# Raw Bass gated cross-attention and spiking FFN block: five hand-synchronised engine streams, split-bf16 scores and a slot-pipelined second stage

A Trainium2 kernel in raw Bass, reviewed for correctness before it was run.

## The reference

~~~python
import numpy as np
import jax
import jax.numpy as jnp
def _softmax(x, axis=-1):
    return jax.nn.softmax(x, axis=axis)
def _gelu(x):
    return jax.nn.gelu(x, approximate=True)
def _silu(x):
    return jax.nn.silu(x)
def _sigmoid(x):
    return jax.nn.sigmoid(x)
def _layernorm(x, axis=-1, eps=1e-05):
    m = jnp.mean(x, axis=axis, keepdims=True)
    v = jnp.var(x, axis=axis, keepdims=True)
    return (x - m) / jnp.sqrt(v + eps)
def _scatter_add(tgt, idx, src, axis=0):
    return tgt.at[idx].add(src)
def _segment_sum(src, seg, n):
    return jax.ops.segment_sum(src, seg, n)
kernel_name = 'mk_flamingo_gated_d1_seqx_r8_dca19f'
def setup_inputs(seed: int=0):
    np.random.seed(seed)
    _w = jnp.asarray
    def _rec_inputs():
        import jax
        import jax.numpy as jnp
        _rk = jax.random.key(seed)
        x = -0.0002928 + 1 * jax.random.normal(jax.random.fold_in(_rk, 1), (32, 128, 128), jnp.float32)
        _lenS = 128 - jax.random.randint(jax.random.fold_in(_rk, 7), (32,), 0, max(1, 128 // 4) + 1, jnp.int32)
        _lenS2 = 128 - jax.random.randint(jax.random.fold_in(_rk, 8), (32,), 0, max(1, 128 // 4) + 1, jnp.int32)
        _ctx_1024P = jax.random.normal(jax.random.fold_in(_rk, 11), (32, 16, 128), jnp.float32)
        _ctx_1024c = jax.random.dirichlet(jax.random.fold_in(_rk, 511), 0.3 * jnp.ones((16,), jnp.float32), (32, 128))
        _ctx_1024t = jnp.einsum('bsk,bkd->bsd', _ctx_1024c, _ctx_1024P)
        _ctx_1024t = _ctx_1024t * jax.lax.rsqrt(jnp.mean(jnp.square(_ctx_1024t)) + 1e-12) * 0.953939
        ctx_1024 = -1.39393e-06 + 0.999914 * (_ctx_1024t + 0.3 * jax.random.normal(jax.random.fold_in(_rk, 611), (32, 128, 128), jnp.float32))
        _g = jax.random.normal(jax.random.fold_in(_rk, 9001), (2, 1), jnp.float32)
        _g = jnp.sign(_g) * jnp.maximum(jnp.abs(_g), 1.0) + (_g == 0) * 1.0
        g_xattn = _g[0]
        g_ffn = _g[1]
        return (x, ctx_1024, g_xattn, g_ffn)
    x, ctx_1024, g_xattn, g_ffn = _rec_inputs()
    def _L0_xattn_setup():
        import jax, jax.numpy as jnp
        import numpy as np
        import math
        N_HEAD = 16
        key = jax.random.key(seed)
        ks = jax.random.split(key, 11)
        B, T, D = (2, 256, 128)
        s = 0.02
        return {'q': jax.random.normal(ks[0], (B, T, D), jnp.float32), 'k': jax.random.normal(ks[1], (B, T, D), jnp.float32), 'v': jax.random.normal(ks[2], (B, T, D), jnp.float32), 'Wq': jax.random.normal(ks[3], (D, D), jnp.float32) * s, 'bq': jax.random.normal(ks[4], (D,), jnp.float32) * s, 'Wk': jax.random.normal(ks[5], (D, D), jnp.float32) * s, 'bk': jax.random.normal(ks[6], (D,), jnp.float32) * s, 'Wv': jax.random.normal(ks[7], (D, D), jnp.float32) * s, 'bv': jax.random.normal(ks[8], (D,), jnp.float32) * s, 'Wc': jax.random.normal(ks[9], (D, D), jnp.float32) * s, 'bc': jax.random.normal(ks[10], (D,), jnp.float32) * s}
    _L0_xattn_all = _L0_xattn_setup()
    _L0_xattn_in = {k: v for k, v in _L0_xattn_all.items() if k in ('Wq', 'bq', 'Wk', 'bk', 'Wv', 'bv', 'Wc', 'bc')}
    del _L0_xattn_all
    def _L0_ffn_setup():
        import jax, jax.numpy as jnp
        import numpy as np
        import math
        BETA = 0.9
        THRESHOLD = 1.0
        NUM_STEPS = 5
        ALPHA = 2.0
        @jax.custom_vjp
        def spike_fn(u):
            return (u > 0).astype(u.dtype)
        def _spike_fwd(u):
            return (spike_fn(u), u)
        def _spike_bwd(u, g):
            s = jnp.pi / 2.0 * ALPHA * u
            return (g * (ALPHA / 2.0) / (1.0 + s * s),)
        spike_fn.defvjp(_spike_fwd, _spike_bwd)
        key = jax.random.key(seed)
        k1, k2, k3 = jax.random.split(key, 3)
        n_embd = 128
        x = jax.random.normal(k1, (4, 256, n_embd), dtype=jnp.float32)
        W_fc = jax.random.normal(k2, (4 * n_embd, n_embd), dtype=jnp.float32) / math.sqrt(n_embd)
        W_proj = jax.random.normal(k3, (n_embd, 4 * n_embd), dtype=jnp.float32) / math.sqrt(4 * n_embd)
        return {'x': x, 'W_fc': W_fc, 'W_proj': W_proj}
    _L0_ffn_all = _L0_ffn_setup()
    _L0_ffn_in = {k: v for k, v in _L0_ffn_all.items() if k in ('W_fc', 'W_proj')}
    del _L0_ffn_all
    return {'x': x, 'ctx_1024': ctx_1024, 'g_xattn': g_xattn, 'g_ffn': g_ffn, 'L0_xattn_Wq': _L0_xattn_in['Wq'], 'L0_xattn_bq': _L0_xattn_in['bq'], 'L0_xattn_Wk': _L0_xattn_in['Wk'], 'L0_xattn_bk': _L0_xattn_in['bk'], 'L0_xattn_Wv': _L0_xattn_in['Wv'], 'L0_xattn_bv': _L0_xattn_in['bv'], 'L0_xattn_Wc': _L0_xattn_in['Wc'], 'L0_xattn_bc': _L0_xattn_in['bc'], 'L0_ffn_W_fc': _L0_ffn_in['W_fc'], 'L0_ffn_W_proj': _L0_ffn_in['W_proj']}
def reference(x, ctx_1024, g_xattn, g_ffn, L0_xattn_Wq, L0_xattn_bq, L0_xattn_Wk, L0_xattn_bk, L0_xattn_Wv, L0_xattn_bv, L0_xattn_Wc, L0_xattn_bc, L0_ffn_W_fc, L0_ffn_W_proj):
    import jax
    import jax.numpy as jnp
    def _L0_xattn_ref(q, k, v, Wq, bq, Wk, bk, Wv, bv, Wc, bc):
        import jax, jax.numpy as jnp
        import numpy as np
        import math
        N_HEAD = 16
        B, T, D = q.shape
        H = N_HEAD
        nd = D // H
        def proj(x, W, b):
            y = x @ W.T + b
            return y.reshape(B, T, H, nd).transpose(0, 2, 1, 3)
        qh = proj(q, Wq, bq)
        kh = proj(k, Wk, bk)
        vh = proj(v, Wv, bv)
        z = jnp.einsum('bhqd,bhkd->bhqk', qh, kh) / math.sqrt(nd)
        mask = jnp.tril(jnp.ones((T, T), dtype=bool))
        z = jnp.where(mask, z, -jnp.inf)
        attn = jax.nn.softmax(z, axis=-2)
        out = jnp.einsum('bhqk,bhkd->bhqd', attn, vh)
        out = out.transpose(0, 2, 1, 3).reshape(B, T, D)
        return out @ Wc.T + bc
    def _L0_ffn_ref(x, W_fc, W_proj):
        import jax, jax.numpy as jnp
        import numpy as np
        import math
        BETA = 0.9
        THRESHOLD = 1.0
        NUM_STEPS = 5
        ALPHA = 2.0
        @jax.custom_vjp
        def spike_fn(u):
            return (u > 0).astype(u.dtype)
        def _spike_fwd(u):
            return (spike_fn(u), u)
        def _spike_bwd(u, g):
            s = jnp.pi / 2.0 * ALPHA * u
            return (g * (ALPHA / 2.0) / (1.0 + s * s),)
        spike_fn.defvjp(_spike_fwd, _spike_bwd)
        h = jnp.square(jax.nn.relu(jnp.einsum('bsd,fd->bsf', x, W_fc)))
        y = jnp.einsum('bsf,df->bsd', h, W_proj)
        def step(mem, _):
            reset = jax.lax.stop_gradient(spike_fn(mem - THRESHOLD))
            mem_new = BETA * mem + y - reset * THRESHOLD
            spk = spike_fn(mem_new - THRESHOLD)
            return (mem_new, spk)
        mem0 = jnp.zeros_like(y)
        _, spks = jax.lax.scan(step, mem0, None, length=NUM_STEPS)
        return jnp.sum(spks, axis=0) / NUM_STEPS
    x = x + jnp.tanh(g_xattn[0]) * _L0_xattn_ref(_layernorm(x, axis=-1), ctx_1024, ctx_1024, L0_xattn_Wq, L0_xattn_bq, L0_xattn_Wk, L0_xattn_bk, L0_xattn_Wv, L0_xattn_bv, L0_xattn_Wc, L0_xattn_bc)
    x = x + jnp.tanh(g_ffn[0]) * _L0_ffn_ref(_layernorm(x, axis=-1), L0_ffn_W_fc, L0_ffn_W_proj)
    return x
_drawn_inputs = setup_inputs
def setup_inputs(seed=0):
    import zlib
    import numpy as np
    out = dict(_drawn_inputs(seed))
    spreads = {}
    factors = {'L0_xattn_Wq': 8.0,
     'L0_xattn_bq': 64.0,
     'L0_xattn_Wk': 8.0,
     'L0_xattn_bk': 26.482,
     'L0_xattn_bv': 4.925}
    for name, (base, spread) in spreads.items():
        noise = np.random.default_rng([zlib.crc32(name.encode()), seed]).standard_normal(out[name].shape)
        drawn = base * np.exp(spread * noise) if base else spread * noise
        out[name] = jnp.asarray(drawn.astype(out[name].dtype))
    for name, factor in factors.items():
        out[name] = (out[name] * factor).astype(out[name].dtype)
    return out
~~~

## The kernel

A first version; none has passed the check yet.

The kernel computes the whole gated block in two stages. Stage 1 normalises `x`, projects q, k and v, splits q and k into three bf16 parts and parks the parts in DRAM. Stage 2 runs 38 pipelined slots. It scores each sequence with the nine part products stacked along the contraction, takes the softmax over queries, applies attention and the gate, then runs the squared-ReLU FFN and five spike steps on pairs of sequences. Every cross-engine hand-over and every buffer reuse is guarded by a counting semaphore, and registers carry the counts in the rolled loops.

~~~python
from contextlib import ExitStack
import concourse.bass as bass
from concourse import mybir
ALU = mybir.AluOpType
ACT = mybir.ActivationFunctionType
AX_X = mybir.AxisListType.X
F32 = mybir.dt.float32
BF16 = mybir.dt.bfloat16
B = 32
T = 128
D = 128
H = 16
ND = D // H
FF = 4 * D
EPS = 1e-5
SCALE = float(ND) ** -0.5
MASKED = -1e30
BETA = 0.9
THRESHOLD = 1.0
STEPS = 5
PG = 4
NPG = B // PG
G = 2
NG = B // G
U = 4
J = H // U
PARTS = 3
PAIRS = [(i, j) for i in range(PARTS) for j in range(PARTS)]
ROWS = 96
STACK_INC = 16 * 2 * len(PAIRS)
SPIKE_OPS = 2 + 3 * (STEPS - 1)
VP = T + ND
assert len(PAIRS) * ND <= ROWS
def gated_block_kernel(nc, x, ctxT, g_xattn, g_ffn, WqT, bq, WkT, bk, WvT, bv, WcT, bc, WfcT, WprojT, out):
    with ExitStack() as ctx:
        def sb(name, shape, dt=F32):
            return ctx.enter_context(nc.sbuf_tensor(name, shape, dt))
        def pb(name):
            return ctx.enter_context(nc.psum_tensor(name, [128, 512], F32))
        def sem(name):
            return ctx.enter_context(nc.semaphore(name))
        wq = sb("wq", [D, D])
        wk = sb("wk", [D, D])
        wv = sb("wv", [D, D])
        wc = sb("wc", [D, D])
        wfc = sb("wfc", [D, FF])
        wproj = sb("wproj", [128, FF // 128, D])
        bq_col = sb("bq_col", [D, 1])
        bq_scaled = sb("bq_scaled", [D, 1])
        bk_col = sb("bk_col", [D, 1])
        bv_row = sb("bv_row", [128, D])
        bc_row = sb("bc_row", [128, D])
        gates = sb("gates", [128, 2])
        tanh_gates = sb("tanh_gates", [128, 2])
        spike_gain = sb("spike_gain", [128, 1])
        ident = sb("ident", [128, 128])
        ident_bf = sb("ident_bf", [128, 128], BF16)
        mask = sb("mask", [T, J * T], BF16)
        minus_half = sb("minus_half", [128, PG])
        eps = sb("eps", [128, PG])
        idle = sb("idle", [128, 1])
        x_all = sb("x_all", [T, B, D])
        v_all = sb("v_all", [T, B, D])
        ctx_t = sb("ctx_t", [D, 2, PG * T])
        stats1 = sb("stats1", [T, PG, 6])
        moments1 = sb("moments1", [T, PG, 2])
        var_eps1 = sb("var_eps1", [T, PG])
        rstd1 = sb("rstd1", [T, PG])
        xn1 = sb("xn1", [T, PG, D])
        xn1_t = sb("xn1_t", [D, PG * T])
        q_parts = sb("q_parts", [D, 2, PARTS, PG * T], BF16)
        k_parts = sb("k_parts", [D, 2, PARTS, PG * T], BF16)
        q_full = sb("q_full", [D, 2, PG * T])
        k_full = sb("k_full", [D, 2, PG * T])
        q_rest = sb("q_rest", [D, PG * T])
        k_rest = sb("k_rest", [D, PG * T])
        q_stack = [sb(f"q_stack{i}", [ROWS, H, G * T], BF16) for i in range(2)]
        k_stack = [sb(f"k_stack{i}", [ROWS, H, G * T], BF16) for i in range(2)]
        probs = [sb(f"probs{i}", [T, H, T]) for i in range(2)]
        neg_max = sb("neg_max", [T, 2, H])
        row_sum = sb("row_sum", [T, 2, H])
        inv_sum = sb("inv_sum", [T, H])
        v_pad = [sb(f"v_pad{i}", [T, U * VP]) for i in range(2)]
        attn_t = sb("attn_t", [D, T])
        stats2 = sb("stats2", [T, 6])
        moments2 = sb("moments2", [T, 2])
        var_eps2 = sb("var_eps2", [T, 1])
        rstd2 = sb("rstd2", [T, 1])
        xn2 = sb("xn2", [T, 2, D])
        xn2_t = sb("xn2_t", [D, G * T])
        relu = sb("relu", [128, 2, 2 * G * T])
        hidden = sb("hidden", [128, 2, 2 * G * T])
        y_t = sb("y_t", [D, G * T])
        mem = sb("mem", [D, G * T])
        charge = sb("charge", [D, G * T])
        count = sb("count", [D, G * T], BF16)
        q_dram = nc.dram_tensor("q_dram", [PARTS, D, B * T], BF16).ap()
        k_dram = nc.dram_tensor("k_dram", [PARTS, D, B * T], BF16).ap()
        bank = [pb(f"bank{i}") for i in range(8)]
        k_ps, q_ps, v_ps, t_ps = bank[0:2], bank[2:4], bank[4:6], bank[6:8]
        s_ps = bank[0:4]
        o_ps = bank[4][:, 0:T]
        y_ps = bank[4][:, 128:128 + D]
        tr_ps = bank[5]
        f_ps = bank[6:8]
        count_ps = tr_ps[:, 256:256 + G * D // 2].bitcast(BF16)
        consts_loaded = sem("consts_loaded")
        x_loaded = [sem(f"x_loaded{i}") for i in range(2)]
        ctx_loaded = [sem(f"ctx_loaded{i}") for i in range(2)]
        zeroed = sem("zeroed")
        tables_ready = sem("tables_ready")
        filled = sem("filled")
        gates_ready = sem("gates_ready")
        gates_scaled = sem("gates_scaled")
        bq_ready = sem("bq_ready")
        stats1_done = sem("stats1_done")
        moments1_ready = sem("moments1_ready")
        var_eps1_ready = sem("var_eps1_ready")
        rstd1_ready = sem("rstd1_ready")
        xn1_ready = sem("xn1_ready")
        xn1_turned = sem("xn1_turned")
        xn1_t_ready = sem("xn1_t_ready")
        k_projected = sem("k_projected")
        q_projected = sem("q_projected")
        v_projected = sem("v_projected")
        k_full_ready = sem("k_full_ready")
        q_full_ready = sem("q_full_ready")
        v_ready = sem("v_ready")
        q_rest_ready = sem("q_rest_ready")
        q_mid_ready = sem("q_mid_ready")
        q_split = sem("q_split")
        k_rest_ready = sem("k_rest_ready")
        k_split = sem("k_split")
        parts_stored = [sem(f"parts_stored{i}") for i in range(2)]
        stack_loaded = [sem(f"stack_loaded{i}") for i in range(2)]
        scores_ready = sem("scores_ready")
        max_ready = sem("max_ready")
        exp_done = sem("exp_done")
        inv_ready = sem("inv_ready")
        v_pad_ready = sem("v_pad_ready")
        pv_done = sem("pv_done")
        attn_t_ready = sem("attn_t_ready")
        y_ready = sem("y_ready")
        bias_added = sem("bias_added")
        x2_ready = sem("x2_ready")
        stats2_done = sem("stats2_done")
        moments2_ready = sem("moments2_ready")
        var_eps2_ready = sem("var_eps2_ready")
        rstd2_ready = sem("rstd2_ready")
        xn2_ready = sem("xn2_ready")
        xn2_turned = sem("xn2_turned")
        xn2_t_ready = sem("xn2_t_ready")
        fc_done = sem("fc_done")
        relu_ready = sem("relu_ready")
        hidden_ready = sem("hidden_ready")
        proj_done = sem("proj_done")
        spike_op_done = sem("spike_op_done")
        count_turned = sem("count_turned")
        result_ready = sem("result_ready")
        stored = sem("stored")
        x_tok = x.rearrange("b t d -> t b d")
        out_tok = out.rearrange("b t d -> t b d")
        N_CONSTS = 14
        def stage1(eng, body):
            body(0, 0)
            body(1, 1)
            with eng.Fori(0, (NPG - 4) // 2) as t:
                body(t * 2 + 2, 2)
                body(t * 2 + 3, 3)
            body(NPG - 2, NPG - 2)
            body(NPG - 1, NPG - 1)
        def stage2(eng, body):
            first, last = 8, B + 6
            for s in range(first):
                body(s, s)
            with eng.Fori(0, (B - first) // 4) as t:
                for i in range(4):
                    body(t * 4 + (first + i), first + i)
            for s in range(B, last):
                body(s, s)
        def loads_of(g, p):
            return 16 * (g // 2 + 1) if isinstance(g, int) else (g - p) * 8 + 16
        def stored_before(g, g0):
            return 32 * (g // 2) if isinstance(g, int) else (g - g0 % 2) * 16
        def live(s0):
            odd = s0 % 2 == 1
            return dict(
                scores=s0 < B,
                attend=1 <= s0 <= B,
                turn=2 <= s0 <= B + 1,
                fc=odd and 3 <= s0 <= B + 1,
                proj=not odd and 4 <= s0 <= B + 2,
                spikes_a=odd and 5 <= s0 <= B + 3,
                spikes_b=not odd and 6 <= s0 <= B + 4,
                finish=odd and 7 <= s0 <= B + 5,
            )
        def group_of(s, s0, lag):
            if isinstance(s, int):
                return (s - lag) // 2
            return ((s - s0) // 2) + (s0 - lag) // 2
        def settle(dve):
            dve.memset(idle[:], 0.0)
        block = ctx.enter_context(nc.Block())
        @block.sync
        def _(sp):
            def load(g, g0):
                p = g0 % 2
                if g0 >= 2:
                    sp.wait_ge(moments1_ready, g - 1)
                sp.dma_start(x_all[:, bass.ds(g * PG, PG), :], x_tok[:, bass.ds(g * PG, PG), :]).then_inc(x_loaded[p], 16)
                if g0 >= 2:
                    sp.wait_ge(k_projected, g - 1)
                    sp.wait_ge(v_projected, g - 1)
                sp.dma_start(ctx_t[:, p, :], ctxT[:, bass.ds(g * (PG * T), PG * T)]).then_inc(ctx_loaded[p], 16)
            def keep_parts(g, g0):
                p = g0 % 2
                for parts, dram, split in ((k_parts, k_dram, k_split), (q_parts, q_dram, q_split)):
                    sp.wait_ge(split, g + 1)
                    sp.dma_start(dram[:, :, bass.ds(g * (PG * T), PG * T)].rearrange("s r t -> r s t"),
                                 parts[:, p, :, :]).then_inc(parts_stored[p], 16)
            def stack(g, g0):
                p = g0 % 2
                if g0 >= 2:
                    sp.wait_ge(scores_ready, g * (G * U) - G * U)
                for c, (i, j) in enumerate(PAIRS):
                    rows = slice(c * ND, (c + 1) * ND)
                    for dst, dram, part in ((q_stack, q_dram, i), (k_stack, k_dram, j)):
                        src = dram[part, :, bass.ds(g * (G * T), G * T)].rearrange("(h d) t -> d h t", d=ND)
                        sp.dma_start(dst[p][rows, :, :], src).then_inc(stack_loaded[p], 16)
            load(0, 0)
            load(1, 1)
            def body(g, g0):
                if g0 < NPG - 2:
                    load(g + 2, g0 + 2)
                keep_parts(g, g0)
            stage1(sp, body)
            sp.wait_ge(zeroed, 2)
            for p in range(2):
                sp.wait_ge(parts_stored[p], 16 * NPG)
            for g in range(2):
                stack(g, g)
            def store(f):
                sp.dma_start(out_tok[:, bass.ds(f * G, G), :], x_all[:, bass.ds(f * G, G), :]).then_inc(stored, 16)
            for g in range(2, 4):
                stack(g, g)
            with sp.Fori(0, (NG - 4) // 2) as t:
                for i in range(2):
                    stack(t * 2 + (4 + i), 4 + i)
                    sp.wait_ge(result_ready, t * 2 + (i + 1))
                    store(t * 2 + i)
            for f in range(NG - 4, NG):
                sp.wait_ge(result_ready, f + 1)
                store(f)
            sp.wait_ge(stored, 16 * NG)
        @block.scalar
        def _(act):
            for dst, src in (
                (gates[:, 0:1], g_xattn.partition_broadcast(128)), (gates[:, 1:2], g_ffn.partition_broadcast(128)),
                (wk[:], WkT), (bk_col[:], bk), (wv[:], WvT), (wq[:], WqT), (bq_col[:], bq),
                (bv_row[:], bv.partition_broadcast(128)), (bc_row[:], bc.partition_broadcast(128)),
                (wc[:], WcT), (wfc[:], WfcT),
            ):
                act.dma_start(dst, src).then_inc(consts_loaded, 16)
            act.dma_start(wproj[:], WprojT.rearrange("(c f) d -> f c d", f=128)).then_inc(consts_loaded, 16)
            act.wait_ge(consts_loaded, 16 * 12)
            act.activation(tanh_gates[:], gates[:], ACT.Tanh).then_inc(gates_ready, 1)
            act.mul(bq_scaled[:], bq_col[:], SCALE).then_inc(bq_ready, 1)
            act.wait_ge(bq_ready, 1)
            def turn_evac(g):
                act.wait_ge(xn1_turned, g + 1)
                act.activation(xn1_t[:], t_ps[0][:], ACT.Copy).then_inc(xn1_t_ready, 1)
            turn_evac(0)
            def body(g, g0):
                p = g0 % 2
                act.wait_ge(k_projected, g + 1)
                if g0 >= 2:
                    act.wait_ge(k_split, g - 1)
                    act.wait_ge(parts_stored[p], stored_before(g, g0))
                act.activation(k_full[:, p, :], k_ps[p][:], ACT.Identity, bias=bk_col[:])
                act.activation(k_parts[:, p, 0, :], k_ps[p][:], ACT.Identity, bias=bk_col[:]).then_inc(k_full_ready, 1)
                act.wait_ge(q_projected, g + 1)
                if g0 >= 2:
                    act.wait_ge(q_split, g - 1)
                act.activation(q_full[:, p, :], q_ps[p][:], ACT.Identity, bias=bq_scaled[:], scale=SCALE)
                act.activation(q_parts[:, p, 0, :], q_ps[p][:], ACT.Identity, bias=bq_scaled[:], scale=SCALE).then_inc(q_full_ready, 1)
                if g0 < NPG - 1:
                    turn_evac(g + 1)
            stage1(act, body)
            def slot(s, s0):
                on = live(s0)
                p = s0 % 2
                def exps(u):
                    act.wait_ge(max_ready, s * U + (u + 1))
                    for j in range(J):
                        h = u * J + j
                        e = act.activation(probs[p][:, h, :], s_ps[u][:, j * T:(j + 1) * T], ACT.Exp,
                                           bias=neg_max[:, p, h:h + 1], accum_out=row_sum[:, p, h:h + 1])
                    e.then_inc(exp_done, 1)
                def relus(half):
                    f = group_of(s, s0, 3)
                    act.wait_ge(fc_done, f * 2 + (half + 1))
                    if s0 >= 5:
                        act.wait_ge(hidden_ready, f * 2 + (half - 1))
                    act.activation(relu[:, half, :], f_ps[half][:], ACT.Relu).then_inc(relu_ready, 1)
                if on["scores"]:
                    if s0 >= 2:
                        act.wait_ge(pv_done, s - 1)
                        act.wait_ge(inv_ready, s - 1)
                    exps(0)
                    exps(1)
                    exps(2)
                if on["fc"]:
                    relus(0)
                if on["scores"]:
                    exps(3)
                if on["fc"]:
                    relus(1)
            stage2(act, slot)
        @block.gpsimd
        def _(pool):
            pool.memset(ident[:], 0.0)
            pool.memset(ident_bf[:], 0.0)
            pool.memset(minus_half[:], -0.5)
            pool.memset(eps[:], EPS)
            pool.memset(mask[:], 0.0).then_inc(filled, 1)
            pool.wait_ge(filled, 1)
            for t in (ident, ident_bf):
                pool.affine_select(out=t[:], in_=t[:], compare_op=ALU.not_equal, fill=1.0, base=0,
                                   pattern=[[-1, 128]], channel_multiplier=1)
            mask_v = mask[:].rearrange("p (j q) -> p j q", j=J)
            pool.affine_select(out=mask_v, in_=mask_v, compare_op=ALU.is_ge, fill=MASKED, base=0,
                               pattern=[[0, J], [1, T]], channel_multiplier=-1).then_inc(tables_ready, 1)
            def rstd1_of(g, g0):
                if g0 >= 1:
                    pool.wait_ge(rstd1_ready, g)
                    pool.wait_ge(xn1_ready, g)
                pool.wait_ge(moments1_ready, g + 1)
                pool.tensor_tensor(var_eps1[:], moments1[:, :, 1], eps[:], ALU.add).then_inc(var_eps1_ready, 1)
                pool.wait_ge(var_eps1_ready, g + 1)
                pool.tensor_tensor(rstd1[:], var_eps1[:], minus_half[:], ALU.pow).then_inc(rstd1_ready, 1)
            for t in q_stack:
                pool.memset(t[:].rearrange("r h t -> r (h t)").bitcast(F32), 0.0)
            rstd1_of(0, 0)
            for t in v_pad:
                last = pool.memset(t[:], 0.0)
            last.then_inc(zeroed, 1)
            def body(g, g0):
                p = g0 % 2
                if g0 < NPG - 1:
                    rstd1_of(g + 1, g0 + 1)
                pool.wait_ge(k_full_ready, g + 1)
                if g0 >= 1:
                    pool.wait_ge(k_split, g)
                pool.tensor_tensor(k_rest[:], k_full[:, p, :], k_parts[:, p, 0, :], ALU.subtract)
                pool.tensor_tensor(k_parts[:, p, 1, :], k_full[:, p, :], k_parts[:, p, 0, :], ALU.subtract).then_inc(k_rest_ready, 1)
                pool.wait_ge(k_rest_ready, g + 1)
                pool.tensor_tensor(k_parts[:, p, 2, :], k_rest[:], k_parts[:, p, 1, :], ALU.subtract).then_inc(k_split, 1)
            stage1(pool, body)
            def slot(s, s0):
                on = live(s0)
                if on["scores"]:
                    if s0 == 0:
                        pool.wait_ge(gates_scaled, 2)
                        pool.wait_ge(xn1_ready, NPG)
                    xs = x_all[:, s, :] if isinstance(s, int) else x_all[:, bass.ds(s, 1), :].squeeze(1)
                    pool.tensor_tensor(xs, xs, bc_row[:], ALU.add).then_inc(bias_added, 1)
                if on["fc"]:
                    f = group_of(s, s0, 3)
                    for half in range(2):
                        pool.wait_ge(relu_ready, f * 2 + (half + 1))
                        if s0 >= 5 and half == 0:
                            pool.wait_ge(proj_done, f)
                        pool.tensor_tensor(hidden[:, half, :], relu[:, half, :], relu[:, half, :], ALU.mult)\
                            .then_inc(hidden_ready, 1)
                if on["attend"]:
                    if s0 >= 2:
                        pool.wait_ge(rstd2_ready, s - 1)
                        pool.wait_ge(xn2_ready, s - 1)
                    pool.wait_ge(moments2_ready, s)
                    pool.tensor_tensor(var_eps2[:], moments2[:, 1:2], eps[:, 0:1], ALU.add).then_inc(var_eps2_ready, 1)
                    pool.wait_ge(var_eps2_ready, s)
                    pool.tensor_tensor(rstd2[:], var_eps2[:], minus_half[:, 0:1], ALU.pow).then_inc(rstd2_ready, 1)
            stage2(pool, slot)
        @block.tensor
        def _(pe):
            pe.wait_ge(tables_ready, 1)
            pe.wait_ge(consts_loaded, 16 * 12)
            def turn(g):
                pe.wait_ge(xn1_ready, g + 1)
                for i in range(PG):
                    t = pe.transpose(t_ps[0][:, i * T:(i + 1) * T], xn1[:, i, :], ident[:])
                t.then_inc(xn1_turned, 1)
            turn(0)
            def body(g, g0):
                p = g0 % 2
                pe.wait_ge(ctx_loaded[p], loads_of(g, p))
                if g0 >= 2:
                    pe.wait_ge(k_full_ready, g - 1)
                pe.matmul(k_ps[p][:], wk[:], ctx_t[:, p, :], start=True, stop=True).then_inc(k_projected, 1)
                pe.wait_ge(xn1_t_ready, g + 1)
                if g0 >= 2:
                    pe.wait_ge(q_full_ready, g - 1)
                pe.matmul(q_ps[p][:], wq[:], xn1_t[:], start=True, stop=True).then_inc(q_projected, 1)
                if g0 >= 2:
                    pe.wait_ge(v_ready, g - 1)
                for i in range(PG):
                    m = pe.matmul(v_ps[p][:, i * D:(i + 1) * D], ctx_t[:, p, i * T:(i + 1) * T], wv[:], start=True, stop=True)
                m.then_inc(v_projected, 1)
                if g0 < NPG - 1:
                    turn(g + 1)
            stage1(pe, body)
            pe.wait_ge(zeroed, 2)
            pe.wait_ge(k_full_ready, NPG)
            pe.wait_ge(q_full_ready, NPG)
            pe.wait_ge(v_ready, NPG)
            def slot(s, s0):
                on = live(s0)
                p = s0 % 2
                buf, i = (s0 // G) % 2, s0 % G
                tok = slice(i * T, (i + 1) * T)
                def scores(u):
                    if u == 0 and i == 0:
                        pe.wait_ge(stack_loaded[buf], ((s - s0) // 4 + (s0 // 4 + 1)) * STACK_INC)
                    if s0 >= 1:
                        pe.wait_ge(exp_done, s * U + (u + 1 - U))
                    pe.matmul(s_ps[u][:], ident_bf[:], mask[:], start=True, stop=False)
                    for j in range(J):
                        h = u * J + j
                        m = pe.matmul(s_ps[u][:, j * T:(j + 1) * T], k_stack[buf][:, h, tok], q_stack[buf][:, h, tok],
                                      start=False, stop=(j == J - 1))
                    m.then_inc(scores_ready, 1)
                def attend(u):
                    if u == 0:
                        pe.wait_ge(v_pad_ready, s)
                        if s0 >= 2:
                            pe.wait_ge(x2_ready, s - 1)
                    for j in range(J):
                        m = pe.matmul(o_ps[32 * j:32 * j + 32, :], v_pad[1 - p][:, u * T + 32 * j:u * T + 32 * j + 32],
                                      probs[1 - p][:, u * J + j, :], start=(u == 0), stop=(u == U - 1))
                    if u == U - 1:
                        m.then_inc(pv_done, 1)
                def fc(c):
                    f = group_of(s, s0, 3)
                    if c == 0:
                        pe.wait_ge(xn2_t_ready, f + 1)
                        if s0 >= 5:
                            pe.wait_ge(spike_op_done, f * SPIKE_OPS + (1 - SPIKE_OPS))
                    if c == 2 and s0 >= 5:
                        pe.wait_ge(relu_ready, f * 2)
                    m = pe.matmul(f_ps[c // 2][:, (c % 2) * G * T:(c % 2 + 1) * G * T], wfc[:, c * 128:(c + 1) * 128],
                                  xn2_t[:], start=True, stop=True)
                    if c % 2 == 1:
                        m.then_inc(fc_done, 1)
                def proj(c):
                    f = group_of(s, s0, 4)
                    if c % 2 == 0:
                        pe.wait_ge(hidden_ready, f * 2 + (c // 2 + 1))
                    m = pe.matmul(f_ps[0][:, 0:G * T], wproj[:, c, :], hidden[:, c // 2, (c % 2) * G * T:(c % 2 + 1) * G * T],
                                  start=(c == 0), stop=(c == FF // 128 - 1))
                    if c == FF // 128 - 1:
                        m.then_inc(proj_done, 1)
                if on["scores"]:
                    scores(0)
                    scores(1)
                    scores(2)
                if on["turn"]:
                    pe.wait_ge(xn2_ready, s - 1)
                    if p == 0 and s0 >= 4:
                        pe.wait_ge(xn2_t_ready, group_of(s, s0, 2))
                    if p == 0 and s0 >= 8:
                        pe.wait_ge(result_ready, group_of(s, s0, 6))
                    pe.transpose(tr_ps[:, p * T:(p + 1) * T], xn2[:, p, :], ident[:]).then_inc(xn2_turned, 1)
                if on["attend"]:
                    attend(0)
                    attend(1)
                if on["finish"]:
                    f = group_of(s, s0, 7)
                    pe.wait_ge(spike_op_done, f * SPIKE_OPS + SPIKE_OPS)
                    if s0 <= B + 1:
                        pe.wait_ge(xn2_t_ready, group_of(s, s0, 3) + 1)
                    for k in range(G):
                        m = pe.transpose(count_ps[:, k * D:(k + 1) * D], count[:, k * T:(k + 1) * T], ident_bf[:])
                    m.then_inc(count_turned, 1)
                if on["scores"]:
                    scores(3)
                if on["attend"]:
                    attend(2)
                    attend(3)
                if on["fc"]:
                    fc(0)
                    fc(1)
                    fc(2)
                if on["proj"]:
                    proj(0)
                    proj(1)
                if on["attend"]:
                    pe.wait_ge(attn_t_ready, s)
                    pe.matmul(y_ps, attn_t[:], wc[:], start=True, stop=True).then_inc(y_ready, 1)
                if on["fc"]:
                    fc(3)
                if on["proj"]:
                    proj(2)
                    proj(3)
            stage2(pe, slot)
        @block.vector
        def _(dve):
            def moments_of(g, g0):
                p = g0 % 2
                if g0 >= 1:
                    dve.wait_ge(moments1_ready, g)
                dve.wait_ge(x_loaded[p], loads_of(g, p))
                settle(dve)
                for i in range(PG):
                    st = dve.bn_stats(stats1[:, i, :], x_all[:, bass.ds(g * PG + i, 1), :].squeeze(1)
                                      if not isinstance(g, int) else x_all[:, g * PG + i, :])
                st.then_inc(stats1_done, 1)
                if g0 >= 1:
                    dve.wait_ge(rstd1_ready, g)
                dve.wait_ge(stats1_done, g + 1)
                settle(dve)
                for i in range(PG):
                    ag = dve.bn_aggr(moments1[:, i, :], stats1[:, i, :])
                ag.then_inc(moments1_ready, 1)
            def normalise(g, g0):
                dve.wait_ge(moments1_ready, g + 1)
                dve.wait_ge(rstd1_ready, g + 1)
                if g0 >= 1:
                    dve.wait_ge(xn1_turned, g)
                for i in range(PG):
                    xs = x_all[:, g * PG + i, :] if isinstance(g, int) else x_all[:, bass.ds(g * PG + i, 1), :].squeeze(1)
                    n = dve.tensor_scalar(xn1[:, i, :], xs, moments1[:, i, 0:1], rstd1[:, i:i + 1], ALU.subtract, ALU.mult)
                n.then_inc(xn1_ready, 1)
            for t in k_stack:
                last = dve.memset(t[64:ROWS, :, :].rearrange("r h t -> r (h t)").bitcast(F32), 0.0)
            last.then_inc(zeroed, 1)
            moments_of(0, 0)
            normalise(0, 0)
            dve.wait_ge(consts_loaded, 16 * 12)
            dve.wait_ge(gates_ready, 1)
            dve.tensor_scalar(spike_gain[:], tanh_gates[:, 1:2], 1.0 / STEPS, None, ALU.mult).then_inc(gates_scaled, 1)
            dve.tensor_scalar(bc_row[:], bc_row[:], tanh_gates[:, 0:1], None, ALU.mult).then_inc(gates_scaled, 1)
            bv_b = bv_row[:].unsqueeze(1).to_broadcast([T, PG, D])
            def body(g, g0):
                p = g0 % 2
                if g0 < NPG - 1:
                    moments_of(g + 1, g0 + 1)
                dve.wait_ge(v_projected, g + 1)
                dve.tensor_tensor(v_all[:, bass.ds(g * PG, PG), :], v_ps[p][:].rearrange("p (b d) -> p b d", b=PG), bv_b,
                                  ALU.add).then_inc(v_ready, 1)
                if g0 < NPG - 1:
                    normalise(g + 1, g0 + 1)
                if g0 >= 1:
                    dve.wait_ge(q_split, g)
                dve.wait_ge(q_full_ready, g + 1)
                dve.tensor_tensor(q_rest[:], q_full[:, p, :], q_parts[:, p, 0, :], ALU.subtract).then_inc(q_rest_ready, 1)
                dve.wait_ge(q_rest_ready, g + 1)
                dve.tensor_copy(q_parts[:, p, 1, :], q_rest[:]).then_inc(q_mid_ready, 1)
                dve.wait_ge(q_mid_ready, g + 1)
                dve.tensor_tensor(q_parts[:, p, 2, :], q_rest[:], q_parts[:, p, 1, :], ALU.subtract).then_inc(q_split, 1)
            stage1(dve, body)
            dve.wait_ge(v_ready, NPG)
            dve.wait_ge(zeroed, 2)
            dve.wait_ge(gates_scaled, 2)
            def slot(s, s0):
                on = live(s0)
                p = s0 % 2
                def seq(b):
                    return x_all[:, b, :] if isinstance(b, int) else x_all[:, bass.ds(b, 1), :].squeeze(1)
                def maxes(u):
                    dve.wait_ge(scores_ready, s * U + (u + 1))
                    if u == 0 and s0 >= 2:
                        dve.wait_ge(exp_done, s * U - U)
                    dve.tensor_reduce(neg_max[:, p, u * J:(u + 1) * J], s_ps[u][:].rearrange("p (j q) -> p j q", j=J),
                                      AX_X, ALU.max, negate=True).then_inc(max_ready, 1)
                def spikes(ops):
                    f = group_of(s, s0, 5 if ops[0] == 0 else 6)
                    for n in ops:
                        done = f * SPIKE_OPS
                        if n == 0:
                            dve.wait_ge(proj_done, f + 1)
                            if s0 >= 7:
                                dve.wait_ge(spike_op_done, f * SPIKE_OPS)
                            op = dve.tensor_copy(y_t[:], f_ps[0][:, 0:G * T])
                        else:
                            dve.wait_ge(spike_op_done, done + n)
                            m = y_t if n <= 3 else mem
                            if n == 1:
                                if s0 >= 7:
                                    dve.wait_ge(count_turned, f)
                                op = dve.tensor_scalar(count[:], y_t[:], THRESHOLD, None, ALU.is_gt)
                            elif n % 3 == 2:
                                op = dve.scalar_tensor_tensor(out=charge[:], in0=m[:], scalar=BETA, in1=y_t[:],
                                                              op0=ALU.mult, op1=ALU.add)
                            elif n % 3 == 0:
                                op = dve.scalar_tensor_tensor(out=mem[:], in0=m[:], scalar=THRESHOLD, in1=charge[:],
                                                              op0=ALU.is_gt, op1=ALU.subtract, reverse1=True)
                            else:
                                op = dve.scalar_tensor_tensor(out=count[:], in0=mem[:], scalar=THRESHOLD, in1=count[:],
                                                              op0=ALU.is_gt, op1=ALU.add)
                        op.then_inc(spike_op_done, 1)
                if on["scores"]:
                    maxes(0)
                    maxes(1)
                    maxes(2)
                if on["attend"]:
                    dve.wait_ge(exp_done, s * U)
                    if s0 >= 2:
                        dve.wait_ge(v_pad_ready, s - 1)
                    dve.reciprocal(inv_sum[:], row_sum[:, 1 - p, :]).then_inc(inv_ready, 1)
                    dve.wait_ge(inv_ready, s)
                    if s0 >= 3:
                        dve.wait_ge(pv_done, s - 2)
                    vb = v_all[:, s - 1, :] if isinstance(s, int) else v_all[:, bass.ds(s - 1, 1), :].squeeze(1)
                    dst = v_pad[1 - p][:].rearrange("p (u r) -> p u r", u=U)[:, :, 0:T]\
                        .rearrange("p u (j c) -> p u j c", j=J)[:, :, :, 0:ND]
                    dve.tensor_tensor(dst, vb.rearrange("p (u j d) -> p u j d", u=U, j=J),
                                      inv_sum[:].rearrange("p (u j) -> p u j", u=U).unsqueeze(3).to_broadcast([T, U, J, ND]),
                                      ALU.mult).then_inc(v_pad_ready, 1)
                if on["turn"] and p == 1:
                    dve.wait_ge(xn2_turned, s - 1)
                    if s0 >= 5:
                        dve.wait_ge(fc_done, group_of(s, s0, 3) * 2)
                    dve.tensor_copy(xn2_t[:], tr_ps[:, 0:G * T]).then_inc(xn2_t_ready, 1)
                if on["scores"]:
                    maxes(3)
                if on["finish"]:
                    f = group_of(s, s0, 7)
                    dve.wait_ge(count_turned, f + 1)
                    xs = x_all[:, bass.ds(f * G, G), :]
                    dve.scalar_tensor_tensor(out=xs, in0=count_ps.rearrange("p (b d) -> p b d", b=G), scalar=spike_gain[:],
                                             in1=xs, op0=ALU.mult, op1=ALU.add).then_inc(result_ready, 1)
                if on["spikes_a"]:
                    spikes(range(0, 7))
                if on["spikes_b"]:
                    spikes(range(7, SPIKE_OPS))
                if on["attend"]:
                    dve.wait_ge(pv_done, s)
                    if s0 >= 2:
                        dve.wait_ge(y_ready, s - 1)
                    dve.tensor_copy(attn_t[:], o_ps).then_inc(attn_t_ready, 1)
                    dve.wait_ge(y_ready, s)
                    dve.wait_ge(bias_added, s)
                    xs = seq(s - 1)
                    dve.scalar_tensor_tensor(out=xs, in0=y_ps, scalar=tanh_gates[:, 0:1], in1=xs,
                                             op0=ALU.mult, op1=ALU.add).then_inc(x2_ready, 1)
                    if s0 >= 2:
                        dve.wait_ge(moments2_ready, s - 1)
                    dve.wait_ge(x2_ready, s)
                    settle(dve)
                    dve.bn_stats(stats2[:], xs).then_inc(stats2_done, 1)
                    dve.wait_ge(stats2_done, s)
                    settle(dve)
                    dve.bn_aggr(moments2[:], stats2[:]).then_inc(moments2_ready, 1)
                if on["attend"]:
                    dve.wait_ge(moments2_ready, s)
                    dve.wait_ge(rstd2_ready, s)
                    if s0 >= 3:
                        dve.wait_ge(xn2_turned, s - 2)
                    dve.tensor_scalar(xn2[:, 1 - p, :], xs, moments2[:, 0:1], rstd2[:],
                                      ALU.subtract, ALU.mult).then_inc(xn2_ready, 1)
            stage2(dve, slot)
_OUT = ((B, T, D), "float32")
def kernel(x, ctx_1024, g_xattn, g_ffn, L0_xattn_Wq, L0_xattn_bq, L0_xattn_Wk, L0_xattn_bk, L0_xattn_Wv,
           L0_xattn_bv, L0_xattn_Wc, L0_xattn_bc, L0_ffn_W_fc, L0_ffn_W_proj):
    import numpy as np
    import concourse.bacc as bacc
    from concourse.bass_utils import run_bass_kernel_spmd
    def t(a):
        return np.ascontiguousarray(np.asarray(a).T)
    wc_rows = np.ascontiguousarray(t(L0_xattn_Wc).reshape(U, J, ND, D).transpose(1, 0, 2, 3).reshape(D, D))
    laid_out = dict(
        x=np.ascontiguousarray(x),
        ctxT=np.ascontiguousarray(np.asarray(ctx_1024).reshape(B * T, D).T),
        g_xattn=np.ascontiguousarray(g_xattn), g_ffn=np.ascontiguousarray(g_ffn),
        WqT=t(L0_xattn_Wq), bq=np.ascontiguousarray(L0_xattn_bq).reshape(D, 1),
        WkT=t(L0_xattn_Wk), bk=np.ascontiguousarray(L0_xattn_bk).reshape(D, 1),
        WvT=t(L0_xattn_Wv), bv=np.ascontiguousarray(L0_xattn_bv),
        WcT=wc_rows, bc=np.ascontiguousarray(L0_xattn_bc),
        WfcT=t(L0_ffn_W_fc), WprojT=t(L0_ffn_W_proj),
    )
    nc = bacc.Bacc("TRN2", target_bir_lowering=False, num_devices=1)
    arrays, args = {}, []
    for name, a in laid_out.items():
        arrays[f"in_{name}"] = a
        args.append(nc.dram_tensor(f"in_{name}", a.shape, mybir.dt.from_np(a.dtype), kind="ExternalInput").ap())
    args.append(nc.dram_tensor("out_0", _OUT[0], mybir.dt.from_np(np.dtype(_OUT[1])), kind="ExternalOutput").ap())
    gated_block_kernel(nc, *args)
    r = run_bass_kernel_spmd(nc, [arrays], core_ids=[0])
    return r.results[0]["out_0"]
~~~

## The check

The check is the build for the chip, then a run in the instruction-level simulator with its race detector on. The run must end, and the outputs must be finite and agree with the reference within bounds. The ways it can end:

A. it passes
B. a data race: two accesses to the same memory (SBUF, PSUM or DRAM) that nothing orders, a PSUM bank conflict among them
C. a semaphore race: a wait that different increments can meet, or an increment or clear that is not ordered with a wait and can change what the wait sees
D. deadlock or hang: instructions wait on each other for ever, whether the build finds the cycle, the simulator stops, or the run times out
E. NaN or inf turns up in an output or on the way
F. wrong values: finite, but they differ from the reference by more than the check allows
G. a read of memory that was never written or still holds another tile's data, or an access out of bounds
H. the build refuses the kernel: no space, an operand or instruction that the hardware rules do not allow, or a check of the builder such as low-precision accumulation
I. the chip stops the program with an error

## The review, before the run

**Space.** SBUF needs about 141 KiB per partition. PSUM uses exactly eight banks, and there are 58 semaphores.

**Stage 1 reuse.**
- `k_ps`, `q_ps` and `v_ps` alternate by parity. PE waits for `k_full_ready`, `q_full_ready` and `v_ready` at `g - 1`.
- `t_ps[0]` and `xn1_t` are freed through `xn1_t_ready` and `q_projected`.
- `k_parts` and `q_parts` are rewritten only after `stored_before`. At g=2 and g=3 that is 32, both DMAs of the earlier group. In register form, `(g - g0 % 2) * 16` gives the same.
- `loads_of` gives 16, 16, 32, 32 and so on. The next load on a semaphore is held until its previous value was consumed.
- SP's final `16 * NPG` = 128 equals 4 groups × 2 DMAs × 16, so the DRAM reads follow all DRAM writes.

**Stack buffers.** `STACK_INC` = 288 = 18 DMAs × 16. Refill waits for `scores_ready` at 8g − 8, which means group g − 2 is scored. Rows 72–95 are contracted but never loaded. They are zero because `q_stack` is cleared whole and `k_stack` from row 64, and SP waits for `zeroed` at 2.

**PSUM in stage 2.**
- Banks 0–3: `scores(u)` waits for the previous slot's `exp_done`, which follows DVE's max.
- Bank 4: `attend(0)` waits for `x2_ready` at s − 1, and the `y_ps` matmul waits for `attn_t_ready`. The PSUM page of the Trainium skill says a start clears bits over the bank in the written quadrants. The four quadrant groups are closed before `y_ps` starts, so no partial sum is lost.
- Bank 5: even turns wait for `xn2_t_ready` and, from slot 8, `result_ready`. The count transposes wait for this slot's `xn2_t_ready`. At slots 35 and 37 that wait is absent, but `spike_op_done` follows the earlier DVE reads in order.
- Bank 6: `proj` waits for `hidden_ready`, hence after the ReLU read. The next `fc(0)` waits for 14(f−1)+1, the `y_t` copy.
- Bank 7: `fc(2)` waits for `relu_ready` at 2f.

**SBUF in stage 2.** `probs` and `row_sum` wait for `pv_done` and `inv_ready` at s − 1. `v_pad` waits for `pv_done` at s − 2, and `xn2` for `xn2_turned` at s − 2. `count` waits for `count_turned` at f. Same-engine reuse (`stats2`, `moments2`, `inv_sum`, `mem`, `idle`) always has a completed later instruction in between.

**Deadlock.** In an odd slot, ACT's `relus(0)` needs `fc(1)`, which needs DVE's first spike op. That op needs `maxes(3)`, which needs PE's `scores(3)`, issued before fc. Pool's rstd follows `relus(1)`, which needs `fc(3)` after `y_ps`; DVE waits for rstd only after consuming y. SP's `result_ready` at 1 falls in slot 7, when groups 0–3 are already requested. No cycle remains.

**Loop edges.** Slots 8–31 run as 6 × 4 with parity and buffer kept. The tail gives f=15 for fc at 33, proj at 34, spikes at 35 and 36, and finish at 37.

**Layout.** `v_pad` is written at 136u+32j+d and read in windows starting at 128u+32j. Head data therefore lands at offset 8u of its window and no other head intrudes. Output row 32j+8u+d matches `wc_rows`. The last column used is 511 of 544.

**Numerics.** Softmax runs along queries for each key, as `axis=-2` asks, and every key keeps its diagonal. −1e30 is finite and its exponential is 0. Nine products of exact bf16 parts keep fp32-level scores. Ops 0–13 reproduce five spike steps, and reversed subtraction gives `charge - spike`. Threshold flips from fp32 rounding should be rare.

**Operands.** Each DVE instruction has at most one PSUM input. The bf16 transposes keep their dtype.

**Least trusted.** The fp32 `attend` matmuls write 32-row outputs, including partition 96, and GpSimd `ALU.pow` must be accepted by the build. The TensorE page lists starts 0/32/64/96, which supports the former. The spike threshold is the remaining numeric exposure.

A 0.70, B 0.06, C 0.03, D 0.03, E 0.01, F 0.07, G 0.02, H 0.07, I 0.01

Forecast: A

## The result

The version passed the check.

## Why

The passing run supports the review's reading. No earlier try and no run with a part left out is shown, so the slips below are worked from the code and not run.

**Score banks.** Before `scores(u)`, PE runs `pe.wait_ge(exp_done, s * U + (u + 1 - U))`. At slot 1, u=0, that is 1, so ACT has finished reading that bank for slot 0. ACT itself waited for DVE's max through `max_ready`. One count lower would be 0, and the mask matmul could overwrite scores still being exponentiated.

**Stack buffers.** Each refill is 18 DMAs of 16, which gives `STACK_INC` = 288. PE waits for 288 on each buffer's first use and 576 on its second. Before refilling, SP runs `sp.wait_ge(scores_ready, g * (G * U) - G * U)`. At g=2 that is 8, meaning slots 0 and 1 are scored. Waiting for one group less would be 0, and the DMA would write rows PE may still be reading.

**Padded rows.** Nine part products fill 72 of the 96 rows. The remaining rows are zeroed in both stacks, and SP passes `sp.wait_ge(zeroed, 2)` before loading. Without the clears, the contraction would read never-written bytes, which the simulator fills with NaN.

**DRAM round trip.** `sp.wait_ge(parts_stored[p], 16 * NPG)` is 128 per parity, which is four groups, two DMAs each, 16 per DMA. Half that value would allow reads of parts not yet stored.

**Bank 6.** This bank carries fc output, then proj output, for one group after another.
- `proj` follows `hidden_ready`, so ReLU has already read the fc output.
- The next `fc(0)` waits for `f * SPIKE_OPS + (1 - SPIKE_OPS)`. At slot 5, f=1, that is 1: the `y_t` copy of group 0.
- This wait carries real weight, because DVE's `xn2_t` copy in the same slot comes before the `y_t` copy. Dropping the `1` would make the wait 0 and let PE overwrite `y` while DVE reads it.

**Banks 4 and 5.** Several waits here appear to repeat an order already held. For example, `xn2_ready` at `s - 1` follows the previous slot's `x2_ready`, `xn2_t` copy and `result_ready` in DVE's program order. In slots 35 and 37, where the `xn2_t_ready` wait is omitted, the order comes from `spike_op_done` instead: DVE raises the awaited counts in slots 34 and 36, after the last `xn2_t` copy (slot 33) and the previous `result_ready`.

**x_all.** Pool adds the gated bias in slot s. DVE adds the attention result for the same sequence in slot s+1, after `dve.wait_ge(bias_added, s)` in that slot's own numbering. SP stores a pair only after `sp.wait_ge(result_ready, f + 1)`, or its register form.

**Head layout.** With `VP = T + ND`, head (u, j) starts at 136u+32j, which is offset 8u of its 32-column window. Each window holds one head. With `VP = T`, all four u would accumulate into the same eight rows and give wrong values.

**Spikes.** Count is updated at ops 1, 4, 7, 10 and 13, which makes five steps in `SPIKE_OPS` = 14. `reverse1=True` gives charge minus reset. Without it the membrane would change sign.

**Not settled.** The run does not show how close the outputs came to the bounds, how many spikes flipped, or whether the `settle` memsets and repeated waits are needed.

## On a chip

Chip timing of the five streams and the chip's result for GpSimd `ALU.pow` are also open; nothing shown covers them.

## The review in hindsight

The review forecast A, and the run agreed. The deciding steps were the counts at the reused places: `scores_ready` at 8g − 8, `fc(0)` waiting for "14(f−1)+1, the `y_t` copy", and the odd-slot deadlock trace through `scores(3)`, `fc(1)`, `y_ps` and Pool's rstd. Checking slots 35 and 37, where a guard is absent, and finding the order in DVE's program order was also sound.

The reuse of `neg_max`, `relu`, `hidden` and `xn2_t` is not traced either way, though the code guards each. The larger gap is an in-place tensor. `x_all` is written by DMA, Pool and DVE and read by the store DMA, yet the review never traces it; `bias_added` does not appear. The order between the engines does hold, through DVE's `x_loaded` waits, Pool's wait for `xn1_ready` at `NPG` before the first bias add, `dve.wait_ge(bias_added, s)` and the `result_ready` waits.

"Threshold flips from fp32 rounding should be rare" was an expectation without numbers. The pass shows only that any flips stayed within the bounds.

## What to carry to other kernels

In a hand-synchronised pipeline, put numbers into each reuse wait at the first slot where it applies, and name the exact instruction that the count stands for. A constant one lower can turn a guard into a wait for zero. Where a guard is missing, look for another semaphore that the other engine does wait on and that is raised by the completion of a later instruction of the same compute engine, before calling it a race. Order of issue on a DMA queue does not in general give such an order of completion. Trace tensors updated in place by several engines as carefully as the double buffers.
